# A change to a kernel

A Trainium2 kernel in raw Bass. Each change is traced through the code before it is run; then its result is given, and at the end why.

## The inputs

From the reference program:

~~~python
kernel_name = 'mk_dlrm_tower_d1_rec_r8_702ea5'
~~~

The reference program's inputs, by name, type and shape:

~~~text
r_dense_x: float32 [2048, 128]
ids: int32 [2048, 26]
tbl_0: float32 [1250, 128]
tbl_1: float32 [12500, 128]
tbl_2: float32 [1250, 128]
tbl_3: float32 [125000, 128]
tbl_4: float32 [1250, 128]
tbl_5: float32 [1250, 128]
tbl_6: float32 [1000, 128]
tbl_7: float32 [1000, 128]
tbl_8: float32 [12500, 128]
tbl_9: float32 [1000, 128]
tbl_10: float32 [1000, 128]
tbl_11: float32 [1000, 128]
tbl_12: float32 [1000, 128]
tbl_13: float32 [1250, 128]
tbl_14: float32 [12500, 128]
tbl_15: float32 [1000, 128]
tbl_16: float32 [1000, 128]
tbl_17: float32 [12500, 128]
tbl_18: float32 [12500, 128]
tbl_19: float32 [1000, 128]
tbl_20: float32 [12500, 128]
tbl_21: float32 [1250, 128]
tbl_22: float32 [1000, 128]
tbl_23: float32 [1250, 128]
tbl_24: float32 [1250, 128]
tbl_25: float32 [12500, 128]
W_top1: float32 [479, 512]
b_top1: float32 [512]
W_top2: float32 [512, 256]
b_top2: float32 [256]
W_top3: float32 [256, 1]
~~~

## The kernel

This version passes the check below.

~~~python
from contextlib import ExitStack
import concourse.bass as bass
from concourse import mybir
F32 = mybir.dt.float32
I32 = mybir.dt.int32
ALU = mybir.AluOpType
ACT = mybir.ActivationFunctionType
B, D, F = 2048, 128, 26
NF = F + 1
H1, H2 = 512, 256
P = 128
SLOT = 32
TILE = P
PAIR = 2 * TILE
STEPS = B // PAIR
S4 = P // SLOT
GROUPS = TILE // S4
QF = 4
QUADS = (NF + QF - 1) // QF
JB = 7
JS = S4 * JB
SETG = 8
SETS = GROUPS // SETG
BANKG = 4
N1, N2 = H1 // P, H2 // P
EVEN = {0: 0, 1: 4, 2: 7}
def quads_before(u, parity):
    return (QUADS * u + 1 - parity) // 2
def tower_kernel(nc, x, ids, tables, w1_pairs, w1_dense, w2, w3, b1, b2, out):
    ctx = ExitStack()
    with ctx:
        sb = lambda name, shape, dt=F32: ctx.enter_context(nc.sbuf_tensor(name, shape, dt))
        ps = lambda name, shape: ctx.enter_context(nc.psum_tensor(name, shape, F32))
        sem = lambda name: ctx.enter_context(nc.semaphore(name))
        ident = sb("ident", [P, P])
        w1z_sb = sb("w1z_sb", [P, JB, H1])
        w1x_sb = sb("w1x_sb", [P, H1])
        w2_sb = sb("w2_sb", [P, N1, H2])
        w3_sb = sb("w3_sb", [P, N2])
        b1_sb = sb("b1_sb", [P, N1])
        b2_sb = sb("b2_sb", [P, N2])
        idx = [sb(f"idx{u}", [P, F], I32) for u in range(2)]
        rows = [sb(f"rows{u}", [P, NF, D]) for u in range(2)]
        emb = [sb(f"emb{u}", [P, TILE, SLOT]) for u in range(2)]
        xT = sb("xT", [P, 2, S4, GROUPS])
        gram = [sb(f"gram{u}", [P, JS, GROUPS]) for u in range(2)]
        z = sb("z", [P, 2 * S4, JB, GROUPS])
        h1 = sb("h1", [P, N1, PAIR])
        h2 = sb("h2", [P, N2, PAIR])
        y_sb = sb("y_sb", [1, B])
        ps_t = [ps(f"ps_t{i}", [P, QF, TILE]) for i in range(2)]
        ps_g = [ps(f"ps_g{i}", [P, 2, 512]) for i in range(2)]
        ps_m = [ps(f"ps_m{i}", [P, 2, PAIR]) for i in range(2)]
        ident_made = sem("ident_made")
        weights_in = sem("weights_in")
        slots_zeroed = sem("slots_zeroed")
        room_seen = sem("room_seen")
        idx_in = [sem(f"idx_in{u}") for u in range(2)]
        x_in = [sem(f"x_in{u}") for u in range(2)]
        rows_in = [[sem(f"rows_in{u}_{k}") for k in range(QUADS)] for u in range(2)]
        quad_transposed = sem("quad_transposed")
        quad_moved = [sem("even_quad_moved"), sem("odd_quad_moved")]
        set_done = sem("set_done")
        set_moved = [sem("set_moved_dve"), sem("set_moved_act")]
        gram_spread = [sem(f"gram_spread{u}") for u in range(2)]
        w1_done = sem("w1_done")
        h1_made = sem("h1_made")
        w2_done = sem("w2_done")
        h2_made = sem("h2_made")
        w3_done = sem("w3_done")
        y_made = sem("y_made")
        y_out = sem("y_out")
        block = ctx.enter_context(nc.Block())
        x_t = x.rearrange("(t p) d -> t p d", p=TILE)
        ids_t = ids.rearrange("(t p) f -> t p f", p=TILE)
        out_row = out.rearrange("b o -> o b")
        quad_fields = [list(range(k * QF, min(NF, (k + 1) * QF))) for k in range(QUADS)]
        SPREADS = 16 * S4 * S4
        @block.gpsimd
        def _(pool):
            nc.gpsimd.memset(ident[:], 0.0).then_inc(ident_made, 1)
            pool.wait_ge(ident_made, 1)
            nc.gpsimd.affine_select(out=ident[:], in_=ident[:], compare_op=ALU.not_equal, fill=1.0, base=0,
                                    pattern=[[-1, P]], channel_multiplier=1).then_inc(ident_made, 1)
            def gather(t, first):
                for u in range(2):
                    pool.wait_ge(idx_in[u], 16 * t + 16)
                    for k in range(QUADS):
                        if not first:
                            pool.wait_ge(quad_transposed, 2 * QUADS * t - 2 * QUADS + QUADS * u + k + 1)
                            pool.sem_inc(room_seen, 1)
                        for f in quad_fields[k]:
                            if f < F:
                                pool.indirect_dma_start(
                                    out=rows[u][:, f, :], out_offset=None, in_=tables[f],
                                    in_offset=bass.IndirectOffsetOnAxis(ap=idx[u][:, f:f + 1], axis=0),
                                ).then_inc(rows_in[u][k], 16)
            gather(0, True)
            with pool.Fori(1, STEPS) as t:
                gather(t, False)
        @block.sync
        def _(sp):
            def load(t, u, first):
                if not first:
                    last = 16 * sum(f < F for f in quad_fields[-1])
                    sp.wait_ge(rows_in[u][QUADS - 1], last * t)
                sp.dma_start(idx[u][:], ids_t[2 * t + u]).then_inc(idx_in[u], 16)
                if not first:
                    sp.wait_ge(quad_transposed, 2 * QUADS * t - QUADS * (1 - u))
                sp.dma_start(rows[u][:, F, :], x_t[2 * t + u]).then_inc(x_in[u], 16)
            def spread(t, u, first):
                if not first and u == 0:
                    sp.wait_ge(w1_done, 2 * t)
                for e in range(2):
                    sp.wait_ge(set_moved[e], 2 * SETS * t + SETS * (u + 1))
                for s in range(S4):
                    for q in range(S4):
                        sp.dma_start(z[SLOT * q:SLOT * (q + 1), S4 * u + s, :, :],
                                     gram[u][SLOT * s:SLOT * (s + 1), JB * q:JB * (q + 1), :]
                                     ).then_inc(gram_spread[u], 16)
            def step(t, first, last):
                for u in range(2):
                    if not last:
                        load(t + 1, u, False)
                    spread(t, u, first)
            load(0, 0, True)
            load(0, 1, True)
            step(0, True, False)
            with sp.Fori(1, STEPS - 1) as t:
                step(t, False, False)
            step(STEPS - 1, False, True)
            sp.wait_ge(y_made, STEPS + 1)
            sp.dma_start(out_row, y_sb[:]).then_inc(y_out, 16)
            sp.wait_ge(y_out, 16)
        def move_quad(eng_wait, copy, t, u, k, first):
            m = QUADS * u + k
            eng_wait(quad_transposed, 2 * QUADS * t + m + 1)
            if k < 2:
                if not first:
                    eng_wait(set_done, 2 * SETS * t - 2 * SETS + SETS * (u + 1))
            n = len(quad_fields[k])
            dst = emb[u][:, :, k * QF:k * QF + n].rearrange("p b f -> p f b")
            if k == QUADS - 1:
                copy(xT[:, u], ps_t[m % 2][:, n - 1, :].rearrange("p (g s) -> p s g", s=S4))
            copy(dst, ps_t[m % 2][:, 0:n, :]).then_inc(quad_moved[m % 2], 1)
        def move_sets(eng_wait, copy, t, u, members, e, first):
            for c in range(SETS):
                eng_wait(set_done, 2 * SETS * t + SETS * u + c + 1)
                if c == 0 and not first:
                    eng_wait(gram_spread[u], SPREADS * t)
                for s in members:
                    for b in range(2):
                        src = ps_g[c % 2][SLOT * s:SLOT * (s + 1), b, 0:BANKG * S4 * NF].rearrange(
                            "p (g s j) -> p s j g", s=S4, j=NF)[:, s]
                        g0 = SETG * c + BANKG * b
                        last = copy(gram[u][SLOT * s:SLOT * (s + 1), 0:NF, g0:g0 + BANKG], src)
                last.then_inc(set_moved[e], 1)
        @block.vector
        def _(dve):
            nc.vector.memset(y_sb[:], 0.0).then_inc(y_made, 1)
            for u in range(2):
                nc.vector.memset(emb[u][:, :, NF:SLOT], 0.0)
                nc.vector.memset(gram[u][:, NF:JS, :], 0.0).then_inc(slots_zeroed, 1)
            def step(t, first):
                for u in range(2):
                    for k in range(QUADS):
                        if (QUADS * u + k) % 2 == 0:
                            move_quad(dve.wait_ge, nc.vector.tensor_copy, t, u, k, first)
                    move_sets(dve.wait_ge, nc.vector.tensor_copy, t, u, (0, 1), 0, first)
                    if u == 0 and not first:
                        finish(t - 1)
            def finish(t):
                dve.wait_ge(w3_done, t + 1)
                nc.vector.tensor_copy(y_sb[:, bass.ts(t, PAIR)].rearrange("o (u g s) -> o u s g", u=2, s=S4),
                                      ps_m[1][0:1, 0, :].rearrange("o (u s g) -> o u s g", u=2, s=S4)).then_inc(y_made, 1)
            step(0, True)
            with dve.Fori(1, STEPS) as t:
                step(t, False)
            finish(STEPS - 1)
        @block.scalar
        def _(act):
            for dst, src in ((b1_sb[:], b1), (b2_sb[:], b2), (w3_sb[:], w3), (w1z_sb[:], w1_pairs), (w1x_sb[:], w1_dense),
                             (w2_sb[:], w2)):
                act.dma_start(dst, src).then_inc(weights_in, 16)
            def layers(t):
                for n in range(N1):
                    act.wait_ge(w1_done, 2 * t + n // 2 + 1)
                    nc.scalar.activation(h1[:, n, :], ps_m[n // 2][:, n % 2, :], ACT.Relu,
                                         bias=b1_sb[:, n:n + 1]).then_inc(h1_made, 1)
            def layer2(t):
                act.wait_ge(w2_done, t + 1)
                for n in range(N2):
                    nc.scalar.activation(h2[:, n, :], ps_m[0][:, n, :], ACT.Relu,
                                         bias=b2_sb[:, n:n + 1]).then_inc(h2_made, 1)
            def step(t, first):
                for u in range(2):
                    for k in range(QUADS):
                        if u == 0 and k == QUADS - 1 and not first:
                            layers(t - 1)
                        if (QUADS * u + k) % 2 == 1:
                            move_quad(act.wait_ge, nc.scalar.copy, t, u, k, first)
                    move_sets(act.wait_ge, nc.scalar.copy, t, u, (2, 3), 1, first)
                    if u == 0 and not first:
                        layer2(t - 1)
            step(0, True)
            act.wait_ge(weights_in, 96)
            with act.Fori(1, STEPS) as t:
                step(t, False)
            layers(STEPS - 1)
            layer2(STEPS - 1)
        @block.tensor
        def _(pe):
            def transposes(t, u, k, first):
                m = QUADS * u + k
                if m >= 2 or not first:
                    pe.wait_ge(quad_moved[m % 2], QUADS * t + m // 2)
                pe.wait_ge(rows_in[u][k], 16 * sum(f < F for f in quad_fields[k]) * (t + 1))
                if k == QUADS - 1:
                    pe.wait_ge(x_in[u], 16 * t + 16)
                for i, f in enumerate(quad_fields[k]):
                    last = nc.tensor.transpose(ps_t[m % 2][:, i, :], rows[u][:, f, :], ident[:])
                last.then_inc(quad_transposed, 1)
            def products(t, u, first):
                for e in range(2):
                    pe.wait_ge(quad_moved[e], QUADS * t + quads_before(u + 1, e))
                for c in range(SETS):
                    if c >= 2 or u == 1 or not first:
                        for e in range(2):
                            pe.wait_ge(set_moved[e], 2 * SETS * t + SETS * u + c - 1)
                    for i in range(SETG):
                        g = SETG * c + i
                        o = (i % BANKG) * S4 * NF
                        last = nc.tensor.matmul(ps_g[c % 2][:, i // BANKG, o:o + S4 * NF],
                                                emb[u][:, S4 * g:S4 * (g + 1), :].rearrange("p s f -> p (s f)"),
                                                emb[u][:, S4 * g:S4 * (g + 1), 0:NF], start=True, stop=True)
                    last.then_inc(set_done, 1)
            def layer1(t):
                for u in range(2):
                    pe.wait_ge(gram_spread[u], SPREADS * t + SPREADS)
                for n in range(N1):
                    if n == N1 // 2:
                        pe.wait_ge(y_made, t + 1)
                    to, cols = ps_m[n // 2][:, n % 2, :], slice(P * n, P * (n + 1))
                    for jj in range(JB):
                        nc.tensor.matmul(to, w1z_sb[:, jj, cols], z[:, :, jj, :], start=jj == 0, stop=False)
                    last = nc.tensor.matmul(to, w1x_sb[:, cols], xT[:].rearrange("p u s g -> p (u s g)"), start=False, stop=True)
                    if n % 2:
                        last.then_inc(w1_done, 1)
            def layer2(t):
                for n in range(N2):
                    for c in range(N1):
                        if n == 0:
                            pe.wait_ge(h1_made, N1 * t + N1)
                        last = nc.tensor.matmul(ps_m[0][:, n, :], w2_sb[:, c, P * n:P * (n + 1)], h1[:, c, :],
                                                start=c == 0, stop=c == N1 - 1)
                last.then_inc(w2_done, 1)
            def layer3(t):
                pe.wait_ge(h2_made, N2 * t + N2)
                for n in range(N2):
                    last = nc.tensor.matmul(ps_m[1][0:1, 0, :], w3_sb[:, n:n + 1], h2[:, n, :], start=n == 0, stop=n == N2 - 1)
                last.then_inc(w3_done, 1)
            def step(t, first):
                for u in range(2):
                    for k in range(QUADS):
                        if u == 0 and k == QUADS - 1 and not first:
                            layer1(t - 1)
                        transposes(t, u, k, first)
                    products(t, u, first)
                    if u == 0 and not first:
                        layer2(t - 1)
                        layer3(t - 1)
            pe.wait_ge(ident_made, 2)
            pe.wait_ge(slots_zeroed, 2)
            pe.wait_ge(weights_in, 96)
            step(0, True)
            with pe.Fori(1, STEPS) as t:
                step(t, False)
            layer1(STEPS - 1)
            layer2(STEPS - 1)
            layer3(STEPS - 1)
def kernel(**inputs):
    import numpy as np
    import concourse.bacc as bacc
    from concourse.bass_utils import run_bass_kernel_spmd
    arrays = {name: np.ascontiguousarray(a) for name, a in inputs.items()}
    w1 = arrays.pop("W_top1")
    pairs = NF * (NF - 1) // 2
    i, j = np.triu_indices(NF, k=1)
    laid = np.zeros((S4, SLOT, JB, H1), w1.dtype)
    laid[j // JB, i, j % JB] = w1[:pairs]
    arrays["w1_pairs"] = laid.reshape(P, JB, H1)
    arrays["w1_dense"] = np.ascontiguousarray(w1[pairs:])
    arrays["w2"] = np.ascontiguousarray(arrays.pop("W_top2").reshape(N1, P, H2).transpose(1, 0, 2))
    arrays["w3"] = np.ascontiguousarray(arrays.pop("W_top3").reshape(N2, P).T)
    arrays["b1"] = np.ascontiguousarray(arrays.pop("b_top1").reshape(N1, P).T)
    arrays["b2"] = np.ascontiguousarray(arrays.pop("b_top2").reshape(N2, P).T)
    nc = bacc.Bacc("TRN2", target_bir_lowering=False, num_devices=1)
    ap = {name: nc.dram_tensor(name, a.shape, mybir.dt.from_np(a.dtype), kind="ExternalInput").ap()
          for name, a in arrays.items()}
    out = nc.dram_tensor("y", (B, 1), F32, kind="ExternalOutput").ap()
    tower_kernel(nc, ap["r_dense_x"], ap["ids"], [ap[f"tbl_{f}"] for f in range(F)], ap["w1_pairs"], ap["w1_dense"],
                 ap["w2"], ap["w3"], ap["b1"], ap["b2"], out)
    return run_bass_kernel_spmd(nc, [arrays], core_ids=[0]).results[0]["y"]
~~~

## The check

Each version is built for the chip and then run in the instruction-level simulator with its race detector on. The run must end, and the outputs must be finite and agree with the reference within bounds. A version can fail by a data race, a semaphore race, a deadlock, NaN or inf, wrong values, a read of memory that it has not written, or a refusal by the build. The simulator fills memory that was never written with NaN and refuses most reads of bytes that still belong to an earlier tile.

## Change 1, to the kernel above

~~~diff
--- before.py
+++ after.py
@@ -2,6 +2,7 @@
 import concourse.bass as bass
 from concourse import mybir
 F32 = mybir.dt.float32
+F32R = mybir.dt.float32r
 I32 = mybir.dt.int32
 ALU = mybir.AluOpType
 ACT = mybir.ActivationFunctionType
@@ -15,73 +16,136 @@
 STEPS = B // PAIR
 S4 = P // SLOT
 GROUPS = TILE // S4
-QF = 4
-QUADS = (NF + QF - 1) // QF
 JB = 7
 JS = S4 * JB
-SETG = 8
+GW = 256
+SETG = 4
 SETS = GROUPS // SETG
-BANKG = 4
 N1, N2 = H1 // P, H2 // P
-EVEN = {0: 0, 1: 4, 2: 7}
-def quads_before(u, parity):
-    return (QUADS * u + 1 - parity) // 2
-def tower_kernel(nc, x, ids, tables, w1_pairs, w1_dense, w2, w3, b1, b2, out):
+OH_FIELDS = (6, 7, 9, 10, 11, 12, 15)
+OH_ROWS = 1000
+KT = 8
+OH_P = OH_ROWS // KT
+KH = KT // 2
+NOH = len(OH_FIELDS)
+HALVES = 2 * NOH
+ITEMS = [list(range(i, min(NOH, i + 2))) for i in range(0, NOH, 2)]
+NI = len(ITEMS)
+GATHERED = tuple(f for f in range(F) if f not in OH_FIELDS)
+NG = len(GATHERED)
+XS = NG
+OS = NG + 1
+SLOT_OF = GATHERED + (F,) + OH_FIELDS
+QF = 4
+QUADS = (NG + 1) // QF
+assert QUADS * QF == NG + 1 and NI % 2 == 0
+def tower_kernel(nc, x, ids, ids_oh, gathered, oh_tables, w1_pairs, w1_dense, w2, w3, b1, b2, out):
     ctx = ExitStack()
     with ctx:
         sb = lambda name, shape, dt=F32: ctx.enter_context(nc.sbuf_tensor(name, shape, dt))
         ps = lambda name, shape: ctx.enter_context(nc.psum_tensor(name, shape, F32))
         sem = lambda name: ctx.enter_context(nc.semaphore(name))
         ident = sb("ident", [P, P])
-        w1z_sb = sb("w1z_sb", [P, JB, H1])
-        w1x_sb = sb("w1x_sb", [P, H1])
-        w2_sb = sb("w2_sb", [P, N1, H2])
+        row_of = sb("row_of", [P, KT], I32)
+        tab = sb("tab", [P, NOH, 2, KT, D], F32R)
+        w1_sb = sb("w1_sb", [P, 2, JB + 1, H1], F32R)
+        w2_sb = sb("w2_sb", [P, 2, N1, H2], F32R)
         w3_sb = sb("w3_sb", [P, N2])
         b1_sb = sb("b1_sb", [P, N1])
         b2_sb = sb("b2_sb", [P, N2])
         idx = [sb(f"idx{u}", [P, F], I32) for u in range(2)]
-        rows = [sb(f"rows{u}", [P, NF, D]) for u in range(2)]
-        emb = [sb(f"emb{u}", [P, TILE, SLOT]) for u in range(2)]
-        xT = sb("xT", [P, 2, S4, GROUPS])
+        rows = [sb(f"rows{u}", [P, NG + 1, D]) for u in range(2)]
+        ids_b = sb("ids_b", [P, NOH, PAIR], I32)
+        onehot = [sb(f"onehot{r}", [P, KH, PAIR], F32R) for r in range(2)]
+        emb = sb("emb", [P, GROUPS, 2, S4, SLOT], F32R)
+        emb_oh = sb("emb_oh", [P, NOH, TILE])
+        xz = sb("xz", [P, 2, 2, S4, GROUPS], F32R)
         gram = [sb(f"gram{u}", [P, JS, GROUPS]) for u in range(2)]
-        z = sb("z", [P, 2 * S4, JB, GROUPS])
+        zh = sb("zh", [P, 2 * S4, JB, GROUPS], F32R)
+        zl = sb("zl", [P, 2 * S4, JB, GROUPS], F32R)
         h1 = sb("h1", [P, N1, PAIR])
+        h1h = sb("h1h", [P, N1, PAIR], F32R)
+        h1l = sb("h1l", [P, N1, PAIR], F32R)
         h2 = sb("h2", [P, N2, PAIR])
-        y_sb = sb("y_sb", [1, B])
+        y_sb = sb("y_sb", [P, 2 * STEPS])
         ps_t = [ps(f"ps_t{i}", [P, QF, TILE]) for i in range(2)]
-        ps_g = [ps(f"ps_g{i}", [P, 2, 512]) for i in range(2)]
+        ps_g = [ps(f"ps_g{i}", [P, SETG, GW]) for i in range(2)]
         ps_m = [ps(f"ps_m{i}", [P, 2, PAIR]) for i in range(2)]
-        ident_made = sem("ident_made")
-        weights_in = sem("weights_in")
-        slots_zeroed = sem("slots_zeroed")
+        consts_made = sem("consts_made")
+        small_in = sem("small_in")
+        chunk_in = [sem(f"chunk_in{r}") for r in range(4)]
+        chunk_h = sem("chunk_h")
+        chunk_l = sem("chunk_l")
+        pads_zeroed = sem("pads_zeroed")
         room_seen = sem("room_seen")
         idx_in = [sem(f"idx_in{u}") for u in range(2)]
+        ids_in = sem("ids_in")
         x_in = [sem(f"x_in{u}") for u in range(2)]
         rows_in = [[sem(f"rows_in{u}_{k}") for k in range(QUADS)] for u in range(2)]
+        onehot_made = sem("onehot_made")
+        onehot_used = sem("onehot_used")
+        item_h = sem("item_h")
+        item_l = sem("item_l")
+        held_h = sem("held_h")
+        held_l = sem("held_l")
         quad_transposed = sem("quad_transposed")
-        quad_moved = [sem("even_quad_moved"), sem("odd_quad_moved")]
+        quad_h = sem("quad_h")
+        quad_l = sem("quad_l")
+        x_kept = sem("x_kept")
         set_done = sem("set_done")
-        set_moved = [sem("set_moved_dve"), sem("set_moved_act")]
+        set_h = sem("set_h")
+        set_moved = sem("set_moved")
         gram_spread = [sem(f"gram_spread{u}") for u in range(2)]
+        z_h = sem("z_h")
+        z_l = sem("z_l")
         w1_done = sem("w1_done")
-        h1_made = sem("h1_made")
+        h1_h = sem("h1_h")
+        h1_l = sem("h1_l")
         w2_done = sem("w2_done")
         h2_made = sem("h2_made")
         w3_done = sem("w3_done")
         y_made = sem("y_made")
         y_out = sem("y_out")
         block = ctx.enter_context(nc.Block())
+        f32 = lambda ap: ap.bitcast(F32)
         x_t = x.rearrange("(t p) d -> t p d", p=TILE)
         ids_t = ids.rearrange("(t p) f -> t p f", p=TILE)
-        out_row = out.rearrange("b o -> o b")
-        quad_fields = [list(range(k * QF, min(NF, (k + 1) * QF))) for k in range(QUADS)]
+        quad_slots = [range(k * QF, (k + 1) * QF) for k in range(QUADS)]
         SPREADS = 16 * S4 * S4
+        ROWS_IN = [16 * sum(v < NG for v in quad_slots[k]) for k in range(QUADS)]
+        ORDER = [w for k in range(max(NI, QUADS)) for w in
+                 ([("item", k)] if k < NI else []) + ([("quad", k)] if k < QUADS else [])]
+        item_fills = [2 * ITEMS[i][-1] + 2 for i in range(NI)]
+        chunks = []
+        for n in range(NOH):
+            rows_of = oh_tables[n].rearrange("(p k) d -> p k d", k=KT)
+            for a in range(2):
+                ks = slice(KH * a, KH * (a + 1))
+                chunks.append((rows_of[:, ks, :], OH_P, tab[0:OH_P, n, 0, ks, :], tab[0:OH_P, n, 1, ks, :]))
+        TAB_CHUNKS = len(chunks)
+        for jj in range(JB + 1):
+            src = w1_pairs[:, jj, :] if jj < JB else w1_dense
+            chunks.append((src, P, w1_sb[:, 0, jj, :], w1_sb[:, 1, jj, :]))
+        for a in range(2):
+            cs = slice(a * N1 // 2, (a + 1) * N1 // 2)
+            chunks.append((w2[:, cs, :], P, w2_sb[:, 0, cs, :], w2_sb[:, 1, cs, :]))
+        flat = [t[:].rearrange("p a b -> p (a b)") for t in (h1, gram[0], gram[1])]
+        stages = [flat[0][:, 0:512], flat[0][:, 512:1024], flat[1][:, 0:512], flat[2][:, 0:512]]
+        def staged(c):
+            src, parts, hi, _ = chunks[c]
+            at = stages[c % 4][0:parts, :]
+            return at if len(hi.shape) == 2 else at.rearrange("p (a b) -> p a b", a=hi.shape[1])
+        def by_vector(part, slots):
+            return emb[:, :, part, :, slots.start:slots.stop].rearrange("p g s f -> p f g s")
+        def grouped(ap):
+            return ap.rearrange("p f (g s) -> p f g s", s=S4)
         @block.gpsimd
         def _(pool):
-            nc.gpsimd.memset(ident[:], 0.0).then_inc(ident_made, 1)
-            pool.wait_ge(ident_made, 1)
+            nc.gpsimd.memset(ident[:], 0.0).then_inc(consts_made, 1)
+            pool.wait_ge(consts_made, 1)
             nc.gpsimd.affine_select(out=ident[:], in_=ident[:], compare_op=ALU.not_equal, fill=1.0, base=0,
-                                    pattern=[[-1, P]], channel_multiplier=1).then_inc(ident_made, 1)
+                                    pattern=[[-1, P]], channel_multiplier=1).then_inc(consts_made, 1)
+            nc.gpsimd.iota(row_of[:], pattern=[[1, KT]], base=0, channel_multiplier=KT).then_inc(consts_made, 1)
             def gather(t, first):
                 for u in range(2):
                     pool.wait_ge(idx_in[u], 16 * t + 16)
@@ -89,10 +153,11 @@
                         if not first:
                             pool.wait_ge(quad_transposed, 2 * QUADS * t - 2 * QUADS + QUADS * u + k + 1)
                             pool.sem_inc(room_seen, 1)
-                        for f in quad_fields[k]:
-                            if f < F:
+                        for v in quad_slots[k]:
+                            if v < NG:
+                                f = GATHERED[v]
                                 pool.indirect_dma_start(
-                                    out=rows[u][:, f, :], out_offset=None, in_=tables[f],
+                                    out=rows[u][:, v, :], out_offset=None, in_=gathered[v],
                                     in_offset=bass.IndirectOffsetOnAxis(ap=idx[u][:, f:f + 1], axis=0),
                                 ).then_inc(rows_in[u][k], 16)
             gather(0, True)
@@ -102,176 +167,295 @@
         def _(sp):
             def load(t, u, first):
                 if not first:
-                    last = 16 * sum(f < F for f in quad_fields[-1])
-                    sp.wait_ge(rows_in[u][QUADS - 1], last * t)
+                    sp.wait_ge(rows_in[u][QUADS - 1], ROWS_IN[-1] * t)
                 sp.dma_start(idx[u][:], ids_t[2 * t + u]).then_inc(idx_in[u], 16)
                 if not first:
                     sp.wait_ge(quad_transposed, 2 * QUADS * t - QUADS * (1 - u))
-                sp.dma_start(rows[u][:, F, :], x_t[2 * t + u]).then_inc(x_in[u], 16)
+                sp.dma_start(rows[u][:, XS, :], x_t[2 * t + u]).then_inc(x_in[u], 16)
+            def load_ids(t, first):
+                if not first:
+                    sp.wait_ge(onehot_made, HALVES * t)
+                sp.dma_start(ids_b[:], ids_oh[:, bass.ts(t, PAIR)].partition_broadcast(P)).then_inc(ids_in, 16)
             def spread(t, u, first):
                 if not first and u == 0:
-                    sp.wait_ge(w1_done, 2 * t)
-                for e in range(2):
-                    sp.wait_ge(set_moved[e], 2 * SETS * t + SETS * (u + 1))
+                    sp.wait_ge(w1_done, N1 * t)
+                sp.wait_ge(set_moved, 2 * SETS * t + SETS * (u + 1))
                 for s in range(S4):
                     for q in range(S4):
-                        sp.dma_start(z[SLOT * q:SLOT * (q + 1), S4 * u + s, :, :],
-                                     gram[u][SLOT * s:SLOT * (s + 1), JB * q:JB * (q + 1), :]
-                                     ).then_inc(gram_spread[u], 16)
+                        sp.dma_start(f32(zl[SLOT * q:SLOT * (q + 1), S4 * u + s, :, :]),
+                                     gram[u][SLOT * s:SLOT * (s + 1), JB * q:JB * (q + 1), :]).then_inc(gram_spread[u], 16)
             def step(t, first, last):
-                for u in range(2):
-                    if not last:
-                        load(t + 1, u, False)
-                    spread(t, u, first)
+                if not last:
+                    load(t + 1, 0, False)
+                    load_ids(t + 1, False)
+                spread(t, 0, first)
+                if not last:
+                    load(t + 1, 1, False)
+                spread(t, 1, first)
             load(0, 0, True)
             load(0, 1, True)
+            load_ids(0, True)
+            for c, (src, _, _, _) in enumerate(chunks):
+                if c >= 4:
+                    sp.wait_ge(chunk_l, c - 3)
+                sp.dma_start(staged(c), src).then_inc(chunk_in[c % 4], 16)
             step(0, True, False)
             with sp.Fori(1, STEPS - 1) as t:
                 step(t, False, False)
             step(STEPS - 1, False, True)
-            sp.wait_ge(y_made, STEPS + 1)
-            sp.dma_start(out_row, y_sb[:]).then_inc(y_out, 16)
-            sp.wait_ge(y_out, 16)
-        def move_quad(eng_wait, copy, t, u, k, first):
-            m = QUADS * u + k
-            eng_wait(quad_transposed, 2 * QUADS * t + m + 1)
-            if k < 2:
-                if not first:
-                    eng_wait(set_done, 2 * SETS * t - 2 * SETS + SETS * (u + 1))
-            n = len(quad_fields[k])
-            dst = emb[u][:, :, k * QF:k * QF + n].rearrange("p b f -> p f b")
-            if k == QUADS - 1:
-                copy(xT[:, u], ps_t[m % 2][:, n - 1, :].rearrange("p (g s) -> p s g", s=S4))
-            copy(dst, ps_t[m % 2][:, 0:n, :]).then_inc(quad_moved[m % 2], 1)
-        def move_sets(eng_wait, copy, t, u, members, e, first):
-            for c in range(SETS):
-                eng_wait(set_done, 2 * SETS * t + SETS * u + c + 1)
-                if c == 0 and not first:
-                    eng_wait(gram_spread[u], SPREADS * t)
-                for s in members:
-                    for b in range(2):
-                        src = ps_g[c % 2][SLOT * s:SLOT * (s + 1), b, 0:BANKG * S4 * NF].rearrange(
-                            "p (g s j) -> p s j g", s=S4, j=NF)[:, s]
-                        g0 = SETG * c + BANKG * b
-                        last = copy(gram[u][SLOT * s:SLOT * (s + 1), 0:NF, g0:g0 + BANKG], src)
-                last.then_inc(set_moved[e], 1)
+            sp.wait_ge(y_made, STEPS)
+            out_s = out.rearrange("(t g s) o -> s g (t o)", s=S4, g=GROUPS)
+            for s in range(S4):
+                sp.dma_start(out_s[s], y_sb[GROUPS * s:GROUPS * (s + 1), :]).then_inc(y_out, 16)
+            sp.wait_ge(y_out, 16 * S4)
+        @block.scalar
+        def _(act):
+            for dst, src in ((b1_sb, b1), (b2_sb, b2), (w3_sb, w3)):
+                act.dma_start(dst[:], src).then_inc(small_in, 16)
+            for c, (_, _, hi, _) in enumerate(chunks):
+                act.wait_ge(chunk_in[c % 4], 16 * (c // 4 + 1))
+                nc.scalar.copy(hi, staged(c)).then_inc(chunk_h, 1)
+            act.wait_ge(chunk_l, len(chunks))
+            act.wait_ge(small_in, 48)
+            def item(t, i):
+                act.wait_ge(onehot_used, HALVES * t + item_fills[i])
+                a, n = ITEMS[i][0], len(ITEMS[i])
+                nc.scalar.copy(emb_oh[:, a:a + n, :], ps_m[i % 2][:, 0:n, TILE:PAIR])
+                nc.scalar.copy(by_vector(0, slice(OS + a, OS + a + n)),
+                               grouped(ps_m[i % 2][:, 0:n, 0:TILE])).then_inc(item_h, 1)
+            def quad(t, u, k):
+                m = QUADS * u + k
+                act.wait_ge(quad_transposed, 2 * QUADS * t + m + 1)
+                nc.scalar.copy(by_vector(0, slice(QF * k, QF * (k + 1))), grouped(ps_t[m % 2][:])).then_inc(quad_h, 1)
+            def move_sets(t, u, first):
+                for c in range(SETS):
+                    act.wait_ge(set_done, 2 * SETS * t + SETS * u + c + 1)
+                    if c == 0 and not first:
+                        act.wait_ge(gram_spread[u], SPREADS * t)
+                    for s in range(S4):
+                        ss = slice(SLOT * s, SLOT * (s + 1))
+                        last = nc.scalar.activation(
+                            gram[u][ss, 0:NF, SETG * c:SETG * (c + 1)].rearrange("p j g -> p g j"),
+                            ps_g[c % 2][ss, :, NF * s:NF * (s + 1)], ACT.Copy, scale=0.5)
+                    last.then_inc(set_h, 1)
+            def split_z(t, u):
+                act.wait_ge(gram_spread[u], SPREADS * t + SPREADS)
+                us = slice(S4 * u, S4 * (u + 1))
+                nc.scalar.copy(zh[:, us], f32(zl[:, us])).then_inc(z_h, 1)
+            def layer1(t):
+                for n in range(N1):
+                    act.wait_ge(w1_done, N1 * t + n + 1)
+                    for to in (h1, h1h):
+                        last = nc.scalar.activation(to[:, n, :], ps_m[n // 2][:, n % 2, :], ACT.Relu,
+                                                    bias=b1_sb[:, n:n + 1])
+                    last.then_inc(h1_h, 1)
+            def layer2(t):
+                act.wait_ge(w2_done, t + 1)
+                for n in range(N2):
+                    last = nc.scalar.activation(h2[:, n, :], ps_m[0][:, n, :], ACT.Relu, bias=b2_sb[:, n:n + 1])
+                last.then_inc(h2_made, 1)
+            def step(t, first):
+                if not first:
+                    act.wait_ge(set_done, 2 * SETS * t)
+                    act.wait_ge(x_kept, 2 * t)
+                    act.wait_ge(held_l, t)
+                for what, k in ORDER:
+                    item(t, k) if what == "item" else quad(t, 0, k)
+                if not first:
+                    split_z(t - 1, 1)
+                    layer1(t - 1)
+                move_sets(t, 0, first)
+                if not first:
+                    layer2(t - 1)
+                act.wait_ge(x_kept, 2 * t + 1)
+                nc.scalar.copy(by_vector(0, slice(OS, NF)), grouped(emb_oh[:])).then_inc(held_h, 1)
+                for k in range(QUADS):
+                    quad(t, 1, k)
+                move_sets(t, 1, first)
+                split_z(t, 0)
+            step(0, True)
+            with act.Fori(1, STEPS) as t:
+                step(t, False)
+            split_z(STEPS - 1, 1)
+            layer1(STEPS - 1)
+            layer2(STEPS - 1)
         @block.vector
         def _(dve):
-            nc.vector.memset(y_sb[:], 0.0).then_inc(y_made, 1)
+            nc.vector.memset(f32(emb[:, :, :, :, NF:SLOT].rearrange("p g h s f -> p (g h s) f")), 0.0)
+            for c, (_, _, hi, lo) in enumerate(chunks):
+                dve.wait_ge(chunk_h, c + 1)
+                nc.vector.tensor_tensor(lo, staged(c), f32(hi), ALU.subtract).then_inc(chunk_l, 1)
             for u in range(2):
-                nc.vector.memset(emb[u][:, :, NF:SLOT], 0.0)
-                nc.vector.memset(gram[u][:, NF:JS, :], 0.0).then_inc(slots_zeroed, 1)
+                nc.vector.memset(gram[u][:, NF:JS, :], 0.0).then_inc(pads_zeroed, 1)
+            dve.wait_ge(consts_made, 3)
+            def fill(t, h, first):
+                n, a = h // 2, h % 2
+                if h == 0:
+                    dve.wait_ge(ids_in, 16 * t + 16)
+                if h >= 2 or not first:
+                    dve.wait_ge(onehot_used, HALVES * t + h - 1)
+                for k in range(KH):
+                    last = nc.vector.tensor_scalar(onehot[h % 2][0:OH_P, k, :], ids_b[0:OH_P, n, :],
+                                                   row_of[0:OH_P, KH * a + k:KH * a + k + 1], None, ALU.is_equal)
+                last.then_inc(onehot_made, 1)
+            def item(t, i):
+                dve.wait_ge(item_h, NI * t + i + 1)
+                a, n = ITEMS[i][0], len(ITEMS[i])
+                slots = slice(OS + a, OS + a + n)
+                nc.vector.tensor_tensor(by_vector(1, slots), grouped(ps_m[i % 2][:, 0:n, 0:TILE]),
+                                        f32(by_vector(0, slots)), ALU.subtract).then_inc(item_l, 1)
+            def quad(t, u, k):
+                m = QUADS * u + k
+                slots = slice(QF * k, QF * (k + 1))
+                dve.wait_ge(quad_h, 2 * QUADS * t + m + 1)
+                nc.vector.tensor_tensor(by_vector(1, slots), grouped(ps_t[m % 2][:]), f32(by_vector(0, slots)),
+                                        ALU.subtract).then_inc(quad_l, 1)
+            def keep_x(t, u, first):
+                dve.wait_ge(quad_l, 2 * QUADS * t + QUADS * (u + 1))
+                if u == 0 and not first:
+                    dve.wait_ge(w1_done, N1 * t)
+                nc.vector.tensor_copy(xz[:, :, u].rearrange("p h s g -> p g h s"),
+                                      f32(emb[:, :, :, :, XS])).then_inc(x_kept, 1)
+            def move_sets(t, u):
+                for c in range(SETS):
+                    dve.wait_ge(set_h, 2 * SETS * t + SETS * u + c + 1)
+                    for s in range(S4):
+                        ss = slice(SLOT * s, SLOT * (s + 1))
+                        to = gram[u][ss, 0:NF, SETG * c:SETG * (c + 1)].rearrange("p j g -> p g j")
+                        last = nc.vector.tensor_tensor(to, ps_g[c % 2][ss, :, NF * (S4 + s):NF * (S4 + s + 1)], to, ALU.add)
+                    last.then_inc(set_moved, 1)
+            def split_z(t, u):
+                dve.wait_ge(z_h, 2 * t + u + 1)
+                us = slice(S4 * u, S4 * (u + 1))
+                nc.vector.tensor_tensor(zl[:, us], f32(zl[:, us]), f32(zh[:, us]), ALU.subtract).then_inc(z_l, 1)
+            def layer1(t):
+                for n in range(N1):
+                    dve.wait_ge(h1_h, N1 * t + n + 1)
+                    nc.vector.tensor_tensor(h1l[:, n, :], h1[:, n, :], f32(h1h[:, n, :]), ALU.subtract).then_inc(h1_l, 1)
+            def keep_y(t):
+                dve.wait_ge(w3_done, t + 1)
+                nc.vector.tensor_copy(y_sb[:, bass.ts(t, 2)], ps_m[1][:, 0, 0:2]).then_inc(y_made, 1)
             def step(t, first):
-                for u in range(2):
-                    for k in range(QUADS):
-                        if (QUADS * u + k) % 2 == 0:
-                            move_quad(dve.wait_ge, nc.vector.tensor_copy, t, u, k, first)
-                    move_sets(dve.wait_ge, nc.vector.tensor_copy, t, u, (0, 1), 0, first)
-                    if u == 0 and not first:
-                        finish(t - 1)
-            def finish(t):
-                dve.wait_ge(w3_done, t + 1)
-                nc.vector.tensor_copy(y_sb[:, bass.ts(t, PAIR)].rearrange("o (u g s) -> o u s g", u=2, s=S4),
-                                      ps_m[1][0:1, 0, :].rearrange("o (u s g) -> o u s g", u=2, s=S4)).then_inc(y_made, 1)
+                filled = 0
+                for what, k in ORDER:
+                    if what == "item":
+                        until = min(HALVES, item_fills[k] + 2)
+                        for h in range(filled, until):
+                            fill(t, h, first)
+                        filled = until
+                        item(t, k)
+                    else:
+                        quad(t, 0, k)
+                if not first:
+                    split_z(t - 1, 1)
+                    layer1(t - 1)
+                keep_x(t, 0, first)
+                move_sets(t, 0)
+                dve.wait_ge(held_h, t + 1)
+                nc.vector.tensor_tensor(by_vector(1, slice(OS, NF)), grouped(emb_oh[:]),
+                                        f32(by_vector(0, slice(OS, NF))), ALU.subtract).then_inc(held_l, 1)
+                for k in range(QUADS):
+                    quad(t, 1, k)
+                keep_x(t, 1, first)
+                if not first:
+                    keep_y(t - 1)
+                move_sets(t, 1)
+                split_z(t, 0)
             step(0, True)
             with dve.Fori(1, STEPS) as t:
                 step(t, False)
-            finish(STEPS - 1)
-        @block.scalar
-        def _(act):
-            for dst, src in ((b1_sb[:], b1), (b2_sb[:], b2), (w3_sb[:], w3), (w1z_sb[:], w1_pairs), (w1x_sb[:], w1_dense),
-                             (w2_sb[:], w2)):
-                act.dma_start(dst, src).then_inc(weights_in, 16)
-            def layers(t):
-                for n in range(N1):
-                    act.wait_ge(w1_done, 2 * t + n // 2 + 1)
-                    nc.scalar.activation(h1[:, n, :], ps_m[n // 2][:, n % 2, :], ACT.Relu,
-                                         bias=b1_sb[:, n:n + 1]).then_inc(h1_made, 1)
-            def layer2(t):
-                act.wait_ge(w2_done, t + 1)
-                for n in range(N2):
-                    nc.scalar.activation(h2[:, n, :], ps_m[0][:, n, :], ACT.Relu,
-                                         bias=b2_sb[:, n:n + 1]).then_inc(h2_made, 1)
-            def step(t, first):
-                for u in range(2):
-                    for k in range(QUADS):
-                        if u == 0 and k == QUADS - 1 and not first:
-                            layers(t - 1)
-                        if (QUADS * u + k) % 2 == 1:
-                            move_quad(act.wait_ge, nc.scalar.copy, t, u, k, first)
-                    move_sets(act.wait_ge, nc.scalar.copy, t, u, (2, 3), 1, first)
-                    if u == 0 and not first:
-                        layer2(t - 1)
-            step(0, True)
-            act.wait_ge(weights_in, 96)
-            with act.Fori(1, STEPS) as t:
-                step(t, False)
-            layers(STEPS - 1)
-            layer2(STEPS - 1)
+            split_z(STEPS - 1, 1)
+            layer1(STEPS - 1)
+            keep_y(STEPS - 1)
         @block.tensor
         def _(pe):
-            def transposes(t, u, k, first):
+            def item(t, i, first):
+                if i >= 2:
+                    pe.wait_ge(item_l, NI * t + i - 1)
+                for n, tb in enumerate(ITEMS[i]):
+                    for a in range(2):
+                        h = 2 * tb + a
+                        pe.wait_ge(onehot_made, HALVES * t + h + 1)
+                        for k in range(KH):
+                            for part in range(2):
+                                last = nc.tensor.matmul(ps_m[i % 2][:, n, :], tab[0:OH_P, tb, part, KH * a + k, :],
+                                                        onehot[h % 2][0:OH_P, k, :],
+                                                        start=(a, k, part) == (0, 0, 0), stop=(a, k, part) == (1, KH - 1, 1))
+                        last.then_inc(onehot_used, 1)
+            def quad(t, u, k, first):
                 m = QUADS * u + k
                 if m >= 2 or not first:
-                    pe.wait_ge(quad_moved[m % 2], QUADS * t + m // 2)
-                pe.wait_ge(rows_in[u][k], 16 * sum(f < F for f in quad_fields[k]) * (t + 1))
-                if k == QUADS - 1:
+                    pe.wait_ge(quad_l, 2 * QUADS * t + m - 1)
+                pe.wait_ge(rows_in[u][k], ROWS_IN[k] * t + ROWS_IN[k])
+                if XS in quad_slots[k]:
                     pe.wait_ge(x_in[u], 16 * t + 16)
-                for i, f in enumerate(quad_fields[k]):
-                    last = nc.tensor.transpose(ps_t[m % 2][:, i, :], rows[u][:, f, :], ident[:])
+                for i, v in enumerate(quad_slots[k]):
+                    last = nc.tensor.transpose(ps_t[m % 2][:, i, :], rows[u][:, v, :], ident[:])
                 last.then_inc(quad_transposed, 1)
             def products(t, u, first):
-                for e in range(2):
-                    pe.wait_ge(quad_moved[e], QUADS * t + quads_before(u + 1, e))
+                pe.wait_ge(quad_l, 2 * QUADS * t + QUADS * (u + 1))
+                if u == 0:
+                    pe.wait_ge(item_l, NI * t + NI)
+                else:
+                    pe.wait_ge(held_l, t + 1)
                 for c in range(SETS):
                     if c >= 2 or u == 1 or not first:
-                        for e in range(2):
-                            pe.wait_ge(set_moved[e], 2 * SETS * t + SETS * u + c - 1)
+                        pe.wait_ge(set_moved, 2 * SETS * t + SETS * u + c - 1)
                     for i in range(SETG):
                         g = SETG * c + i
-                        o = (i % BANKG) * S4 * NF
-                        last = nc.tensor.matmul(ps_g[c % 2][:, i // BANKG, o:o + S4 * NF],
-                                                emb[u][:, S4 * g:S4 * (g + 1), :].rearrange("p s f -> p (s f)"),
-                                                emb[u][:, S4 * g:S4 * (g + 1), 0:NF], start=True, stop=True)
+                        last = nc.tensor.matmul(ps_g[c % 2][:, i, 0:2 * S4 * NF],
+                                                emb[:, g, 0].rearrange("p s f -> p (s f)"),
+                                                emb[:, g, :, :, 0:NF].rearrange("p h s f -> p (h s) f"),
+                                                start=True, stop=True)
                     last.then_inc(set_done, 1)
+            def three(to, w, cols, blocks):
+                terms = [(w[:, wp, b, cols], v[vp]) for wp, vp in ((0, 0), (0, 1), (1, 0)) for b, v in enumerate(blocks)]
+                for n, (lhs, rhs) in enumerate(terms):
+                    last = nc.tensor.matmul(to, lhs, rhs, start=n == 0, stop=n == len(terms) - 1)
+                return last
             def layer1(t):
-                for u in range(2):
-                    pe.wait_ge(gram_spread[u], SPREADS * t + SPREADS)
+                pe.wait_ge(z_l, 2 * t + 2)
+                pe.wait_ge(x_kept, 2 * t + 2)
+                blocks = [(zh[:, :, jj, :], zl[:, :, jj, :]) for jj in range(JB)]
+                blocks.append([xz[:, h].rearrange("p u s g -> p (u s g)") for h in range(2)])
                 for n in range(N1):
-                    if n == N1 // 2:
-                        pe.wait_ge(y_made, t + 1)
-                    to, cols = ps_m[n // 2][:, n % 2, :], slice(P * n, P * (n + 1))
-                    for jj in range(JB):
-                        nc.tensor.matmul(to, w1z_sb[:, jj, cols], z[:, :, jj, :], start=jj == 0, stop=False)
-                    last = nc.tensor.matmul(to, w1x_sb[:, cols], xT[:].rearrange("p u s g -> p (u s g)"), start=False, stop=True)
-                    if n % 2:
-                        last.then_inc(w1_done, 1)
+                    three(ps_m[n // 2][:, n % 2, :], w1_sb, slice(P * n, P * (n + 1)), blocks).then_inc(w1_done, 1)
             def layer2(t):
+                pe.wait_ge(h1_l, N1 * t + N1)
                 for n in range(N2):
-                    for c in range(N1):
-                        if n == 0:
-                            pe.wait_ge(h1_made, N1 * t + N1)
-                        last = nc.tensor.matmul(ps_m[0][:, n, :], w2_sb[:, c, P * n:P * (n + 1)], h1[:, c, :],
-                                                start=c == 0, stop=c == N1 - 1)
+                    last = three(ps_m[0][:, n, :], w2_sb, slice(P * n, P * (n + 1)),
+                                 [(h1h[:, c, :], h1l[:, c, :]) for c in range(N1)])
                 last.then_inc(w2_done, 1)
             def layer3(t):
-                pe.wait_ge(h2_made, N2 * t + N2)
-                for n in range(N2):
-                    last = nc.tensor.matmul(ps_m[1][0:1, 0, :], w3_sb[:, n:n + 1], h2[:, n, :], start=n == 0, stop=n == N2 - 1)
+                pe.wait_ge(h2_made, t + 1)
+                for u in range(2):
+                    for n in range(N2):
+                        last = nc.tensor.matmul(ps_m[1][:, 0, u:u + 1], h2[:, n, TILE * u:TILE * (u + 1)],
+                                                w3_sb[:, n:n + 1], start=n == 0, stop=n == N2 - 1)
                 last.then_inc(w3_done, 1)
             def step(t, first):
-                for u in range(2):
-                    for k in range(QUADS):
-                        if u == 0 and k == QUADS - 1 and not first:
-                            layer1(t - 1)
-                        transposes(t, u, k, first)
-                    products(t, u, first)
-                    if u == 0 and not first:
-                        layer2(t - 1)
-                        layer3(t - 1)
-            pe.wait_ge(ident_made, 2)
-            pe.wait_ge(slots_zeroed, 2)
-            pe.wait_ge(weights_in, 96)
+                for what, k in ORDER:
+                    if what == "item":
+                        if k == 1 and not first:
+                            pe.wait_ge(quad_l, 2 * QUADS * t)
+                        item(t, k, first)
+                    else:
+                        quad(t, 0, k, first)
+                if not first:
+                    pe.wait_ge(item_l, NI * t + NI)
+                    layer1(t - 1)
+                products(t, 0, first)
+                if not first:
+                    layer2(t - 1)
+                for k in range(QUADS):
+                    quad(t, 1, k, first)
+                if not first:
+                    layer3(t - 1)
+                products(t, 1, first)
+            pe.wait_ge(consts_made, 3)
+            pe.wait_ge(pads_zeroed, 2)
+            pe.wait_ge(small_in, 48)
+            pe.wait_ge(chunk_l, len(chunks))
             step(0, True)
             with pe.Fori(1, STEPS) as t:
                 step(t, False)
@@ -283,11 +467,16 @@
     import concourse.bacc as bacc
     from concourse.bass_utils import run_bass_kernel_spmd
     arrays = {name: np.ascontiguousarray(a) for name, a in inputs.items()}
+    arrays["ids_oh"] = np.ascontiguousarray(arrays["ids"][:, list(OH_FIELDS)].T)
     w1 = arrays.pop("W_top1")
     pairs = NF * (NF - 1) // 2
-    i, j = np.triu_indices(NF, k=1)
+    row = np.zeros((NF, NF), np.int64)
+    a, b = np.triu_indices(NF, k=1)
+    row[a, b] = row[b, a] = np.arange(pairs)
+    i, j = np.nonzero(~np.eye(NF, dtype=bool))
+    vec = np.array(SLOT_OF)
     laid = np.zeros((S4, SLOT, JB, H1), w1.dtype)
-    laid[j // JB, i, j % JB] = w1[:pairs]
+    laid[j // JB, i, j % JB] = w1[row[vec[i], vec[j]]]
     arrays["w1_pairs"] = laid.reshape(P, JB, H1)
     arrays["w1_dense"] = np.ascontiguousarray(w1[pairs:])
     arrays["w2"] = np.ascontiguousarray(arrays.pop("W_top2").reshape(N1, P, H2).transpose(1, 0, 2))
@@ -298,6 +487,7 @@
     ap = {name: nc.dram_tensor(name, a.shape, mybir.dt.from_np(a.dtype), kind="ExternalInput").ap()
           for name, a in arrays.items()}
     out = nc.dram_tensor("y", (B, 1), F32, kind="ExternalOutput").ap()
-    tower_kernel(nc, ap["r_dense_x"], ap["ids"], [ap[f"tbl_{f}"] for f in range(F)], ap["w1_pairs"], ap["w1_dense"],
+    tower_kernel(nc, ap["r_dense_x"], ap["ids"], ap["ids_oh"], [ap[f"tbl_{f}"] for f in GATHERED],
+                 [ap[f"tbl_{f}"] for f in OH_FIELDS], ap["w1_pairs"], ap["w1_dense"],
                  ap["w2"], ap["w3"], ap["b1"], ap["b2"], out)
     return run_bass_kernel_spmd(nc, [arrays], core_ids=[0]).results[0]["y"]
~~~

### Trace

1. Hunks in order.
   - Constants: `SETG = 4`, so SETS = 8. NOH = 7, HALVES = 14, NI = 4, NG = 19, QUADS = 5.
   - Buffers: hi/lo F32R pairs (`tab`, `w1_sb`, `w2_sb`, `emb`, `xz`, `zh/zl`, `h1h/h1l`), `onehot`, `ids_b`, `emb_oh`, and `y_sb` as [128,16]. `ps_g` is [P,4,256]; `ps_t` and `ps_m` are unchanged.
   - Semaphores: h/l pairs replace the even/odd ones, and `w1_done` now counts N1 per step.
   - Pool: iota, and gathers for 19 fields.
   - SP: `load_ids`, chunk staging, spread into `zl`, four output DMAs.
   - ACT and DVE: hi copy, then lo subtraction, for items, quads, sets, z and h1.
   - PE: one-hot items, three-term layers, `layer3` with swapped operands.
   - Host: symmetric `w1_pairs` and `ids_oh`.

2. SBUF bytes per partition.
   - ident 512, row_of 32, tab 57344, w1_sb 32768, w2_sb 8192, w3/b1/b2 32, idx 208, rows 20480. Subtotal 119568.
   - ids_b 7168, onehot 8192, emb 32768, emb_oh 3584, xz 2048. Subtotal 173328.
   - gram 7168, zh+zl 14336, h1 family 12288, h2 2048, y_sb 64. Total 209232.
   - The Trainium skill (SBUF) gives about 208 KiB usable, so about 3,600 bytes remain before small padding. It fits.

3. PSUM. Each `ps_t` is 4*128*4 = 2048 bytes, one bank. Each `ps_g` is 4096 bytes, two banks. Each `ps_m` is 2*256*4 = 2048 bytes, exactly one bank. The total is 2+4+2 = 8 banks. A product writes 216 columns at offset 256*i, so it stays in one bank.

4. Staging: do the chunks collide with later data? The stages lie in `h1`, `gram[0]` and `gram[1]`, 512 columns each, and gram holds 896. Chunk c ≥ 4 waits `chunk_l >= c - 3`, so the prior user of that slot is subtracted. The DVE memsets of gram pads follow all subtractions. ACT waits `chunk_l` for all 24 chunks before any item. Closed.

5. One-hot ring and deadlock at t=0.
   - DVE fills h0..h5. h4 needs `onehot_used` 3 and h5 needs 4, and both come from PE item 0, which needs only h0..h3.
   - Next, h6..h9 need used 5..8 from item 1, whose halves 4..7 follow in order.
   - Item 2 waits `item_l` 1, which DVE gives before it fills h6.
   - At t=1, h0 waits 13 and h1 waits 14, both reached by t=0's last item. No cycle.

6. Quads. For m=5 at t, PE waits `quad_l >= 10t+4`; bank 1 was last used by m=3, whose lo is count 10t+4. For m=0 at t=1 the wait is 9; bank 0's last user m=8 gives 9. ACT reads the bank first and DVE only after `quad_h`, so the two readers are ordered.

7. Single `emb`.
   - Before u=1's quads, ACT has waited for every `set_done` in `move_sets(t, 0)` and for `x_kept 2t+1`. Before the next step it waits `set_done 16t`, `x_kept 2t` and `held_l t`.
   - DVE lo writes follow ACT's hi. Pads 27..31 are zeroed by the first memset, before `pads_zeroed`. No unwritten byte reaches `emb[:, g, 0]`.

8. Sets. ACT reads ps_g and signals `set_h`; DVE then reads and signals `set_moved`. PE waits `16t+8u+c-1`: for t=0, c=2 that is 1, which is set 0 moved. The two banks of a `ps_g` are refilled only after that. Ordered.

9. z and loop coupling. `spread(t,0)` waits `w1_done 4t`, so layer1(t-1) has finished reading zh/zl. SP's `load(t+1,1)` waits `quad_transposed 10(t+1)`, reached by step t's own quads, which do not need `spread(t,1)`. layer1(t) then needs `z_l 2t+2`, supplied in step t+1 after ACT's split. No cycle.

10. ps_m reuse across phases.
    - layer1 follows `item_l 4t+4`, so both item readers are done.
    - layer2 follows all four `h1_l`, hence all ACT reads. layer3 follows `h2_made`.
    - Can step t+1's item 1 overwrite ps_m[1] while `keep_y(t-1)` reads it? `quad_l` alone would allow it, but PE's item 0 first waits `onehot_made 14(t+1)+1`, and that fill comes after keep_y on DVE's strict FIFO. Closed.

11. Inside layer1, what keeps ACT off a bank that PE still writes?
    - The old code had `if n % 2: last.then_inc(w1_done, 1)` and ACT waited `2 * t + n // 2 + 1`: one count per full bank.
    - The new code has `three(ps_m[n // 2][:, n % 2, :], ...).then_inc(w1_done, 1)` for every n, and ACT's `act.wait_ge(w1_done, N1 * t + n + 1)`.
    - At t=0, run in step 1: n=0 writes ps_m[0] columns 0..255, with 3*8 = 24 matmuls, and `w1_done` becomes 1. ACT's wait of 1 passes and it reads `ps_m[0][:, 0, :]` twice.
    - PE goes straight on to n=1, 24 matmuls into `ps_m[0][:, 1, :]`, with no wait between. By step 3 these are bytes 1024..2047 of the same 2 KiB bank, on all 128 partitions.

12. Could another wait close it? In layer1 PE waits only `z_l` and `x_kept` before the loop. ACT before n=0 waits `gram_spread[1]`, which concerns earlier data. Nothing orders ACT's n=0 read against PE's n=1 writes. The same pair recurs at n=2/3 in ps_m[1], and for every t up to 15. The Trainium skill (PSUM) says a TensorE write and a ScalarE read of one bank × quadrant at once collide even at disjoint columns, and should be guarded by bank. The suspicion stands.

13. Values.
    - With scale 0.5, both triangles of hi·hi plus hi·lo sum to hh + h_i l_j + h_j l_i, and `laid` gives both orders the same weight.
    - y row s*32+g matches the output view `(t g s)` with t = 16 tiles.
    - The three-term products drop only lo·lo.
    - Operands: the is_equal compare takes an int32 [P,1] scalar, which the Trainium skill allows on VectorE. F32R operands come from ACT/DVE outputs, except the zero pads of `emb`, written through an F32 view; the Trainium skill does not say how the build judges that.

14. Forecast. Waits, space and numerics appear consistent. The fault met first should be in step 1's layer1(0): ACT evacuates half of a ps_m bank while PE accumulates into the other half, with no ordering. A build refusal over F32R views is the lesser risk. A bank conflict is expected.

Verdict before the run: it fails with a data race (chance of passing: 24 in 100).

### Result

The version was refused by the build.

~~~text
ValueError: Your last dimension for y ap.ap=[[4, 32], [128, 16]] isn't contiguous! This results in O(n) DMAs for 1 element each. Fix or silence with `dma_start(..., allow_slow_non_contiguous=True)` or `with nc.allow_non_contiguous_dma(reason=...)`, which add [1, 1] padding
  line 490, in kernel: tower_kernel(nc, ap["r_dense_x"], ap["ids"], ap["ids_oh"], [ap[f"tbl_{f}"] for f in GATHERED],
  line 166, in tower_kernel: @block.sync
  line 209, in _: sp.dma_start(out_s[s], y_sb[GROUPS * s:GROUPS * (s + 1), :]).then_inc(y_out, 16)
~~~

## Trying a fix

The build refuses `sp.dma_start(out_s[s], y_sb[GROUPS * s:GROUPS * (s + 1), :])`. The y-side pattern `[[4, 32], [128, 16]]` has 32 groups at step 4 and 16 tiles at step 128, so its last dimension moves single elements. The change's `(t g s) o -> s g (t o)` view, matching swapped `layer3` and the `[P, 2 * STEPS]` `y_sb`, sets it off. This repair puts batch order along an SBUF row. One closing product with `ident` turns `y_sb` into 16 rows of 128; VectorE reorders `(s g)` into `(g s)`, and one DMA writes contiguous rows. This keeps `layer3`. Separately, step 11's bank hazard would remain: the first `w1_done` count releases ScalarE before TensorE's second half. Waiting for counts 2 and 4 per step closes it.

~~~diff
--- before.py
+++ after.py
@@ -69,4 +69,5 @@
         h2 = sb("h2", [P, N2, PAIR])
         y_sb = sb("y_sb", [P, 2 * STEPS])
+        y_row = sb("y_row", [2 * STEPS, P])
         ps_t = [ps(f"ps_t{i}", [P, QF, TILE]) for i in range(2)]
         ps_g = [ps(f"ps_g{i}", [P, SETG, GW]) for i in range(2)]
@@ -204,9 +205,7 @@
                 step(t, False, False)
             step(STEPS - 1, False, True)
-            sp.wait_ge(y_made, STEPS)
-            out_s = out.rearrange("(t g s) o -> s g (t o)", s=S4, g=GROUPS)
-            for s in range(S4):
-                sp.dma_start(out_s[s], y_sb[GROUPS * s:GROUPS * (s + 1), :]).then_inc(y_out, 16)
-            sp.wait_ge(y_out, 16 * S4)
+            sp.wait_ge(y_made, STEPS + 1)
+            sp.dma_start(out.rearrange("(t p) o -> t (p o)", p=TILE), y_row[:]).then_inc(y_out, 16)
+            sp.wait_ge(y_out, 16)
         @block.scalar
         def _(act):
@@ -245,5 +244,5 @@
             def layer1(t):
                 for n in range(N1):
-                    act.wait_ge(w1_done, N1 * t + n + 1)
+                    act.wait_ge(w1_done, N1 * t + 2 * (n // 2) + 2)
                     for to in (h1, h1h):
                         last = nc.scalar.activation(to[:, n, :], ps_m[n // 2][:, n % 2, :], ACT.Relu,
@@ -368,4 +367,7 @@
             layer1(STEPS - 1)
             keep_y(STEPS - 1)
+            dve.wait_ge(w3_done, STEPS + 1)
+            nc.vector.tensor_copy(y_row[:].rearrange("t (g s) -> t s g", s=S4),
+                                  ps_m[1][0:2 * STEPS, 0, 0:P].rearrange("t (s g) -> t s g", s=S4)).then_inc(y_made, 1)
         @block.tensor
         def _(pe):
@@ -463,4 +465,6 @@
             layer2(STEPS - 1)
             layer3(STEPS - 1)
+            pe.wait_ge(y_made, STEPS)
+            nc.tensor.matmul(ps_m[1][0:2 * STEPS, 0, 0:P], y_sb[:], ident[:], start=True, stop=True).then_inc(w3_done, 1)
 def kernel(**inputs):
     import numpy as np
~~~

Each output row is now 128 contiguous elements. TensorE waits for the last `keep_y` before reusing `ps_m[1]`; `w3_done` and `y_made` each reach `STEPS + 1`, without a cycle. The new row costs 512 bytes, for 209744. The refusal stopped the build before the ScalarE, VectorE and TensorE blocks were traced, so the F32R pads written through an F32 view and the int32 compare scalar remain untested. Those hidden build risks weigh most. Chance of passing: 62 in 100.

The patched version was refused by the build.

~~~text
DOES NOT COMPILE: (Matmult: I-1732)Source Kernel "kernel:"File "kernel.py",line 408 [INTERNAL_ERROR] [NCC_IXCG864] ISA check failed
 6# 0x000055FC273C259B in bin/walrus_driver
[cut]
~~~

### A second try, on top of the first

The first fault is gone: the output DMA no longer stops the build, and code generation hid behind it. The new message names Matmult I-1732 at `kernel.py` line 408, which counts to the `ps_g` product of `products`. No rule is printed and the trace is cut. Its moving operand takes `0:NF`, hence eight runs of 27 at step 32, 216 columns. The other F32R products stream 256 columns in runs of 32 or 256. The odd run is likely what fails the check: the kernel above had it in plain F32, and the change made `emb` F32R. A repair has to give even runs. Streaming all of `emb[:, g]` gives 256 contiguous columns, exactly `GW`; both evacuations must then step by `SLOT`, not `NF`. No other F32R product has an odd run.

~~~diff
--- before.py
+++ after.py
@@ -236,5 +236,5 @@
                         last = nc.scalar.activation(
                             gram[u][ss, 0:NF, SETG * c:SETG * (c + 1)].rearrange("p j g -> p g j"),
-                            ps_g[c % 2][ss, :, NF * s:NF * (s + 1)], ACT.Copy, scale=0.5)
+                            ps_g[c % 2][ss, :, SLOT * s:SLOT * s + NF], ACT.Copy, scale=0.5)
                     last.then_inc(set_h, 1)
             def split_z(t, u):
@@ -322,5 +322,6 @@
                         ss = slice(SLOT * s, SLOT * (s + 1))
                         to = gram[u][ss, 0:NF, SETG * c:SETG * (c + 1)].rearrange("p j g -> p g j")
-                        last = nc.vector.tensor_tensor(to, ps_g[c % 2][ss, :, NF * (S4 + s):NF * (S4 + s + 1)], to, ALU.add)
+                        at = SLOT * (S4 + s)
+                        last = nc.vector.tensor_tensor(to, ps_g[c % 2][ss, :, at:at + NF], to, ALU.add)
                     last.then_inc(set_moved, 1)
             def split_z(t, u):
@@ -406,7 +407,7 @@
                     for i in range(SETG):
                         g = SETG * c + i
-                        last = nc.tensor.matmul(ps_g[c % 2][:, i, 0:2 * S4 * NF],
+                        last = nc.tensor.matmul(ps_g[c % 2][:, i, :],
                                                 emb[:, g, 0].rearrange("p s f -> p (s f)"),
-                                                emb[:, g, :, :, 0:NF].rearrange("p h s f -> p (h s) f"),
+                                                emb[:, g].rearrange("p h s f -> p (h s f)"),
                                                 start=True, stop=True)
                     last.then_inc(set_done, 1)
~~~

The product takes the same 256-column contiguous form as the one-hot products, which come earlier in the instruction stream. Four outputs fill a `ps_g` pair exactly, 1024 bytes each, none crossing a bank. Pads were zeroed before `pads_zeroed` and the columns they add to the product go unread. SBUF and semaphores do not change. The unnamed ISA rule is the main risk; after it come races or rounding bounds that no run has yet reached. Chance of passing: 77 in 100.

The patched version passed the check.

The pass confirms both build cures together: the contiguous store, and one contiguous run of 256 elements for the moving operand of the `ps_g` product (not run on a chip). The odd-run rule fits the pass but is inferred: no rule was printed, and the same patch also widened the product's output from 216 to 256 columns. The `w1_done` edit was tested by no run alone; it gives up ScalarE's work on half a `ps_m` bank while TensorE fills the other. Each product now also writes 40 columns that nothing reads. The change's aims stay.

## Why change 1 failed

The deciding rule comes from the builder's message: a DRAM-side last dimension has to be contiguous unless explicitly allowed. The Trainium skill (DMA) gives the reason: a strided last dimension lowers to one descriptor per element. The earlier kernel's `out_row = out.rearrange("b o -> o b")` kept a last step of 1.

Behind it stood a second refusal, an ISA check on the F32R product in `products`. The runs bear out that product as the place: with all `SLOT` slots streamed and the output widened to match, the build accepts it. That an odd innermost run is what the F32R form forbids is the likely rule. On that reading, the plain F32 `emb` protected the same `0:NF` slice before the change.

On a chip. The build refuses this version, so no program exists and nothing reaches a chip.

The trace in hindsight. Step 13 met the faulty store and tested only its values: "y row s*32+g matches the output view". It never formed the steps of that view. Step 1 listed "four output DMAs" without returning to their access patterns. It also counted the sets among the "hi copy, then lo subtraction" pairs. There ScalarE stores half of the hi·hi product and VectorE adds the hi·lo product with `ALU.add`.

Step 3 noted that a product writes 216 columns and tested only the bank limit, not the shape of the runs that the F32R matmul reads. Steps 13 and 14 put the F32R risk in the views. The F32 view of the pads was kept and passed the build, while the product itself was refused.

Steps 11 and 12 read the changed `w1_done` counting correctly: no wait orders ScalarE's read of one half of a `ps_m` bank against TensorE's writes to the other half. The build stopped before that could be simulated, and the patched version orders the pair, so no run shows what the check would have said. Step 12's "for every t up to 15" is wrong: STEPS is 2048 / 256 = 8, so the last t is 7; 16 is the number of 128-row tiles. Step 14 ranked the race before build refusals, although the build comes first. The recounted figures of steps 2, 3, 5, 6 and 8 hold.

To carry over. When a change reorders a DMA through `rearrange`, write out the [step, count] pairs of the DRAM side and check that the last dimension steps 1 or that the code explicitly allows otherwise, besides checking that the values land in the right places. When it gives a matmul operand a new dtype, write out the operand's runs too and compare them with those of the other products of that dtype. Build rules on new patterns and dtypes rank before any race, since they are met first.
